# A change to a kernel

A Trainium2 kernel in raw Bass. Each change is traced through the code before it is run; then its result is given, and at the end why.

## The inputs

The reference program's inputs, by name, type and shape:

~~~text
L0_attn_query: float32 [1, 2048, 128]
L0_attn_gain: float32 []
L0_attn_w_q: float32 [128, 128]
L0_attn_w_k: float32 [128, 128]
L0_attn_w_v: float32 [128, 128]
L0_attn_w_o: float32 [128, 128]
L0_ffn_W_r: float32 [128, 128]
L0_ffn_W_k: float32 [128, 128]
L0_ffn_W_v: float32 [128, 128]
L0_ffn_mu_r: float32 [128]
L0_ffn_mu_k: float32 [128]
L1_attn_W1: float32 [128, 128]
L1_attn_b1: float32 [128]
L1_attn_W2: float32 [128, 16]
L1_attn_b2: float32 [16]
L1_attn_W3: float32 [128, 16]
L1_attn_b3: float32 [16]
L1_attn_Wl1: float32 [128, 128]
L1_attn_bl1: float32 [128]
L1_attn_Wl2: float32 [128, 128]
L1_attn_bl2: float32 [128]
L1_attn_Wf1: float32 [256, 128]
L1_attn_bf1: float32 [128]
L1_attn_Wf2: float32 [128, 128]
L1_attn_bf2: float32 [128]
L1_attn_state_init: float32 [1, 128, 16]
L1_attn_A: float32 [128, 16]
L1_ffn_w1_w: float32 [512, 128]
L1_ffn_w1_s: float32 [512]
L1_ffn_w2_w: float32 [512, 128]
L1_ffn_w2_s: float32 [512]
L1_ffn_h1_w: float32 [512, 512]
L1_ffn_h1_s: float32 [512]
L1_ffn_h2_w: float32 [512, 512]
L1_ffn_h2_s: float32 [512]
L1_ffn_w3_w: float32 [128, 512]
L1_ffn_w3_s: float32 [128]
~~~

## The kernel

This version passes the check below. Parts that the changes do not touch are left out, as marked.

~~~python
from contextlib import ExitStack
import numpy as np
import concourse.bass as bass
from concourse import mybir
F32 = mybir.dt.float32
F32R = mybir.dt.float32r
ALU = mybir.AluOpType
ACT = mybir.ActivationFunctionType
AX = mybir.AxisListType
P = 128
CH = 512
HEADS = 16
HD = P // HEADS
NS = 16
GN = 2
# ... lines 16 to 18 left out
LN_EXP = "natural_log_exp_and_others"
MU_R, MU_K, BL1, BL2, BF1, BF2, B1, S3, S1, S2, SH1, SH2, B23 = 0, 1, 2, 3, 4, 5, 6, 7, 8, 12, 16, 20, 24
# ... lines 21 to 23 left out
def build(nc, t, out):
    x_d = t["x"]
    out_d = out.rearrange("a (n p) c -> (a p) n c", p=P)
    T = x_d.shape[1]
    NCH = T // CH
    NT = T // P
    TPC = CH // P
    HID = t["w_mlp"].shape[2]
    KH = HID // P
# ... lines 33 to 35 left out
    with ctx:
        def sb(name, shape, dt=F32):
            return ctx.enter_context(nc.sbuf_tensor(name, shape, dt))
        def sem(name):
            return ctx.enter_context(nc.semaphore(name))
        ps = ctx.enter_context(nc.psum_tensor("ps", [P, 8, CH], F32))
        ident = sb("ident", [P, P])
        ones = sb("ones", [P, P])
        centre = sb("centre", [P, P])
        centre_r = sb("centre_r", [P, P], F32R)
        ones_n = sb("ones_n", [32, P])
        res_centre = sb("res_centre", [P, P])
# ... lines 48 to 54 stand in the diff
        wqk = sb("wqk", [P, 2, 2 * P], F32R)
        woT = sb("woT", [P, P])
        sm = sb("sm", [P, P])
        smax = sb("smax", [P, 1])
        ssum = sb("ssum", [P, 1])
        srec = sb("srec", [P, 1])
        prob = sb("prob", [P, P])
        u_sb = sb("u_sb", [P, P])
        mix = sb("mix", [P, P])
# ... lines 64 to 71 stand in the diff
        eps_ln = sb("eps_ln", [P, 1])
        h0sel = sb("h0sel", [96, NS, P], F32R)
        one_state = sb("one_state", [96, NS])
        amin = sb("amin", [P, NS])
        amax = sb("amax", [P, NS])
# ... lines 77 to 83 left out
        ss = sb("ss", [P, NCH * 2, 2, 2, HEADS])
        qkrec = sb("qkrec", [P, NCH * 2, 2, HEADS])
# ... lines 86 to 95 left out
        x1r, x1_f32 = sb_and_f32("x1r", T + 2)
        xr = sb("xr", [P, 2, T], F32R)
        bx1, bs1, bs2, bs3, bx2, bxt, bdl = [sb(n, [P, T]) for n in ("bx1", "bs1", "bs2", "bs3", "bx2", "bxt", "bdl")]
# ... lines 99 to 102 left out
        FILL = T // HID
# ... lines 104 to 106 left out
        vbuf = [b.rearrange("p (k n) -> p k n", k=GN)
                for b in (bx1[:, :], bx2[:, :], bs2[:, :], x1_f32[:, 0, 2:], x1_f32[:, 1, 2:],
                          bs1[:, :], bs3[:, :])]
        NB = len(vbuf)
        zmax = t_f32[:, 1, 0:2 * CH]
# ... lines 112 to 114 left out
        DELTA_BANK, SUM_BANK = 4, 6
        delta_ps = ps[:, DELTA_BANK:DELTA_BANK + 2, :]
        hbuf = [b[:, :].rearrange("p (k n) -> p k n", k=KH) for b in (bs2, bs1)]
        low_max = sb("low_max", [P, NLOW])
        low_any = sb("low_any", [P, 1])
        ld_x = [sem(f"ld_x{c}") for c in range(NCH)]
        ld_f = [sem(f"ld_f{j}") for j in range(NFILL)]
        ld_wa, ld_vec, ld_w0, ld_w1, ld_h0, stored = [
            sem(n) for n in ("ld_wa", "ld_vec", "ld_w0", "ld_w1", "ld_h0", "stored")]
        pads, ident_ok, mask_ok, consts = [sem(n) for n in ("pads", "ident_ok", "mask_ok", "consts")]
# ... lines 125 to 132 stand in the diff
            sem(n) for n in ("fill_hi0", "fill_hi", "fill_lo", "state_mask")]
        x_hi, x_lo, qk_mm, sq_ok, k_ok, ss_ok, nrm_ok, nrm_step, qn_ok = [
            sem(n) for n in ("x_hi", "x_lo", "qk_mm", "sq_ok", "k_ok", "ss_ok", "nrm_ok", "nrm_step", "qn_ok")]
        idle_mm = sem("idle_mm")
# ... lines 137 to 146 stand in the diff
        f1_mm, f1_ok, xt_mm, xt_ok, d_mm, d_min, d_exp, d_ln, d_ok, d_ps = [
            sem(n) for n in ("f1_mm", "f1_ok", "xt_mm", "xt_ok", "d_mm", "d_min", "d_exp", "d_ln",
                             "d_ok", "d_ps")]
        c_mm, c_full, c_hi, c_lo, bc_ok, bc_mm, w_ok, o2_ok = [
            sem(n) for n in ("c_mm", "c_full", "c_hi", "c_lo", "bc_ok", "bc_mm", "w_ok", "o2_ok")]
        e_t, e_v, e_zp, e_vp, e_da, e_ch0, e_ch1, e_p1, e_p, e_add, e_add_last, e_sum = [
            sem(n) for n in ("e_t", "e_v_dve", "e_z_pool", "e_v_pool", "e_da", "e_ch0", "e_ch1", "e_p1", "e_p", "e_add",
                             "e_add_last", "e_sum")]
# ... lines 155 to 162 stand in the diff
            sem(n) for n in ("o_mm", "o_y", "o_T", "o_st", "o_stat", "o_mv", "o_sd", "o_rs", "o_ok")]
        def cs(c):
            return slice(c * CH, (c + 1) * CH)
        def full(b):
            return b.bitcast(F32)
        def mm3(dst, w, xs, start=True, stop=True):
            nc.tensor.matmul(dst, w[0], xs[0], start=start, stop=False)
            nc.tensor.matmul(dst, w[0], xs[1], start=False, stop=False)
            return nc.tensor.matmul(dst, w[1], xs[0], start=False, stop=stop)
        def pair(w, *i):
            return w[(slice(None), *i, 0)], w[(slice(None), *i, 1)]
        def parts(b, c, shift=0):
            s = slice(c * CH + shift, (c + 1) * CH + shift)
            return b[:, 0, s], b[:, 1, s]
        def wait_split(eng, lo_sem, c):
            eng.wait_ge(lo_sem, c + 1)
        def v_on_pool(e, j):
            return j == 1 and e in (1, 2, 3, 5, 6, 9, 10, 11, 13)
        def v_by_dve(last):
            return sum(not v_on_pool(e, j) for e in range(last + 1) for j in range(GN))
        SOFTPLUS_TOP = 30.0
        def group_states(e):
            return [(e % NG) * GN + j for j in range(GN)]
# ... lines 186 to 198 left out
        OUT_BANK = 6
# ... lines 200 to 245 left out
        def _(pool):
# ... lines 247 to 277 left out
            def c_parts(c):
                pool.wait_ge(c_full, c + 1)
                g.tensor_copy(tr[0:96, 0, cs(c)], bs3[0:96, cs(c)]).then_inc(c_hi, 1)
                pool.wait_ge(c_hi, c + 1)
                g.tensor_tensor(tr[32:64, 0, cs(c)], bs3[32:64, cs(c)], full(tr[32:64, 0, cs(c)]),
                                ALU.subtract).then_inc(c_lo, 1)
                pool.wait_ge(c_lo, c + 1)
            def direct(c):
                pool.wait_ge(d_ok, c + 1)
                pool.wait_ge(w_ok, c + 1)
                g.tensor_tensor(bxt[:, cs(c)], bxt[:, cs(c)], bdl[:, cs(c)], ALU.mult).then_inc(o2_ok, 1)
            on_pool = [(e, j, n) for e in range(NE) for j, n in enumerate(group_states(e)) if v_on_pool(e, j)]
            def z_product(r):
# ... lines 291 to 293 left out
                if e >= NG:
                    pool.wait_ge(d_ok, NCH)
                else:
                    pool.wait_ge(d_ok, 2)
                g.tensor_scalar(zmax, bdl[:, pair_tokens(e)], amax[:, n:n + 1], 0.0, ALU.mult,
                                ALU.add).then_inc(e_zp, 1)
            def v_sum(r):
                e, j, n = on_pool[r]
                pool.wait_ge(e_zp, r + 1)
# ... lines 303 to 320 stand in the diff
                if r < len(on_pool) and on_pool[r][0] == e + 2:
                    z_product(r)
                    v_sum(r)
                    r += 1
                if e in POOL_ADDS:
                    pool.wait_ge(e_p, e + 1)
                    if e == NE - 2:
                        pool.wait_ge(x3_lo, 1)
                    b = vbuf[e % NB]
                    g.tensor_tensor(b[:, 0, :], b[:, 0, :], b[:, 1, :], ALU.add).then_inc(e_add, 1)
# ... lines 331 to 334 left out
            for i in range(NCH // 2):
# ... lines 336 to 346 left out
        def _(act):
# ... lines 348 to 357 left out
            a.activation(woT[:, :], ps[:, 7, 2 * P:3 * P], ACT.Copy).then_inc(woT_ok, 1)
            def head_sd(h):
                g0, g1 = NORM_GROUPS[h]
                act.wait_ge(ss_ok, g1)
                a.activation(ss[:, g0:g1], ss[:, g0:g1], ACT.Sqrt, scale=1.0 / HD).then_inc(nrm_ok, 1)
            for p in range(2 * NCH):
# ... lines 364 to 368 left out
                a.activation(k_sb[:, 2 * p:2 * p + 2, :], qk[:, :, 1, :], ACT.Copy).then_inc(k_ok, 1)
                if p == NCH + 1:
                    head_sd(0)
            head_sd(1)
            def state_weights(n0, n1):
                for n in range(n0, n1):
                    a.activation(h0sel[:, n, :], h0T[:, :], ACT.Copy, scale=one_state[:, n:n + 1]).then_inc(h0sel_ok, 1)
            act.wait_ge(h0f_ok, 3)
# ... lines 377 to 390 stand in the diff
            state_weights(9, 11)
            act.wait_ge(u_mm, 1)
            a.activation(u_sb[:, :], ps[:, 1, 0:P], ACT.Copy).then_inc(u_ok, 1)
            act.wait_ge(ld_w1, 16)
            a.activation(w1[:, :, 0, :], w1raw[:, :, :], ACT.Copy).then_inc(w1_hi, 1)
            def fill_high(f0, f1):
                act.wait_ge(ld_f[f0 // FILL], 16)
                a.activation(wf[:, f0:f1, 0, :], wf_raw[:, f0:f1, :], ACT.Copy).then_inc(fill_hi, 1)
            fill_high(*fill_span(1))
            def low_magnitude(j):
                f0, f1 = LOW_SPANS[j]
                act.wait_ge(fill_lo, f1)
                if j:
                    act.wait_ge(low_ok, j)
                a.activation(magnitudes[:, 0:(f1 - f0) * HID].rearrange("p (f c) -> p f c", c=HID),
                             full(wf[:, f0:f1, 1, :]), ACT.Abs, accum_out=low_max[:, j:j + 1]).then_inc(low_ok, 1)
            def square(mm_sem, sq_sem, c):
                act.wait_ge(mm_sem, c + 1)
                a.activation(bs1[:, cs(c)], ps[:, 4 + c, :], ACT.Square).then_inc(sq_sem, 1)
            def rstd_of(var_sem, ln_sem, rs_sem, c):
                act.wait_ge(var_sem, c + 1)
                a.activation(bs2[:, cs(c)], ps[:, c, :], ACT.Ln, bias=eps_ln[:, :]).then_inc(ln_sem, 1)
                act.wait_ge(ln_sem, c + 1)
                a.activation(bs2[:, cs(c)], bs2[:, cs(c)], ACT.Exp, scale=-0.5).then_inc(rs_sem, 1)
            square(y1_mm, y1_sq, 0)
            for c in range(NCH):
# ... lines 417 to 427 stand in the diff
                act.wait_ge(l1_mm, c + 1)
                a.activation(bs1[:, cs(c)], ps[:, 4 + c, :], ACT.Relu, bias=vec[:, BL1:BL1 + 1]).then_inc(l1_ok, 1)
            def layer2(c):
                act.wait_ge(l2_mm, c + 1)
                a.activation(bs3[:, cs(c)], ps[:, c, :], ACT.Tanh, bias=vec[:, BL2:BL2 + 1]).then_inc(l2_ok, 1)
            def fusion(c):
                act.wait_ge(f1_mm, c + 1)
                a.activation(bs1[:, cs(c)], ps[:, 4 + c, :], ACT.Relu, bias=vec[:, BF1:BF1 + 1]).then_inc(f1_ok, 1)
            def log_exp(c, count=1):
                s = slice(c * CH, (c + count) * CH)
                act.wait_ge(d_min, c + count)
                a.activation(bs1[:, s], bs1[:, s], ACT.Exp).then_inc(d_exp, count)
            def log_ln(c, count=1):
                s = slice(c * CH, (c + count) * CH)
# ... lines 442 to 462 stand in the diff
            rstd_of(y2_var, y2_ln, y2_rs, 3)
# ... lines 464 to 476 stand in the diff
                act.wait_ge(c_mm, c + count)
                s = slice(c * CH, (c + count) * CH)
                a.activation(bs3[0:96, s].rearrange("p (k n) -> p k n", n=CH), ps[0:96, c:c + count, :],
                             ACT.Identity, bias=vec[0:96, B23:B23 + 1]).then_inc(c_full, count)
            def state_t(e):
                if e == 0:
                    act.wait_ge(d_ok, 2)
                if e == 5:
                    act.wait_ge(d_ok, NCH)
                if e == 6:
                    act.wait_ge(c_lo, NCH)
                if e >= NB:
                    act.wait_ge(e_sum, 2 * (e - NB + 1))
                for j, n in enumerate(group_states(e)):
                    a.activation(vbuf[e % NB][:, j, :], bdl[:, pair_tokens(e)], ACT.Exp,
                                 scale=amin[:, n:n + 1]).then_inc(e_t, 1)
            def state_da(e):
                on_pool = (e + 1) * GN - v_by_dve(e)
# ... lines 495 to 497 left out
                a.activation(vbuf[e % NB][:, :, :], vbuf[e % NB][:, :, :], ACT.Exp, scale=-1.0, bias=1.0).then_inc(e_da, 1)
            def y3_square(c):
                act.wait_ge(e_sum, 2 * NG * (c // 2 + 1) - 1 + c % 2)
                a.activation(bdl[:, cs(c)], ps[:, SUM_BANK + c % 2, :], ACT.Square).then_inc(y3_sq, 1)
            def y3_log(c):
                act.wait_ge(y3_var, c + 1)
                a.activation(bdl[:, cs(c)], ps[:, VAR_BANK[c], :], ACT.Ln, bias=eps_ln[:, :]).then_inc(y3_ln, 1)
# ... lines 505 to 529 stand in the diff
                    state_t(e + 2)
                if e == NE - 1:
                    y3_log(0)
# ... lines 533 to 540 left out
            def norm_sd(i, k):
                act.wait_ge(o_mv, 2 * i + k + 1)
                a.activation(rstd[:, k, :], mv[:, k, :, 1], ACT.Sqrt, scale=1.0 / P, bias=eps_ln[:, :]).then_inc(o_sd, 1)
            act.wait_ge(e_sum, 2 * (NG + 2))
            for i in range(NCH // 2):
                for stage, s in ((0, S1), (1, SH1), (2, SH2)):
# ... lines 547 to 550 left out
                    for k in range(2):
# ... lines 552 to 555 left out
                        for o in range(KH):
# ... lines 557 to 560 left out
                            a.activation(hbuf[k][:, o, :], ring(mbank(i, stage, k, o)),
                                         ACT.Gelu if stage else ACT.Silu,
                                         scale=vec[:, s + o:s + o + 1]).then_inc(m_act, 1)
# ... lines 564 to 567 left out
            norm_sd(NCH // 2 - 1, 0)
            norm_sd(NCH // 2 - 1, 1)
        @block.vector
        def _(dve):
            v = nc.vector
            v.memset(ones[:, :], 1.0 / P).then_inc(o_ok, 1)
            dve.wait_ge(o_ok, 1)
            v.memset(ones_n[:, :], 1.0).then_inc(consts, 1)
            v.memset(full(x1r[:, :, 0:2]), 0.0).then_inc(consts, 1)
            v.memset(eps_ln[:, :], EPS_LN).then_inc(consts, 1)
            dve.wait_ge(ident_ok, 1)
            v.tensor_scalar(centre[:, :], ident[:, :], 1.0 / P, None, ALU.subtract).then_inc(consts, 1)
            dve.wait_ge(consts, 4)
            v.tensor_copy(centre_r[:, :], centre[:, :]).then_inc(consts, 1)
            v.tensor_scalar(res_centre[:, :], centre[:, :], float(res_gain), None, ALU.mult).then_inc(consts, 1)
            def x_high(c):
                dve.wait_ge(ld_x[c], 16)
                v.tensor_copy(xr[:, 0, cs(c)], bx2[:, cs(c)]).then_inc(x_hi, 1)
            def x_low(c):
                dve.wait_ge(x_hi, c + 1)
                v.tensor_tensor(xr[:, 1, cs(c)], bx2[:, cs(c)], full(xr[:, 0, cs(c)]), ALU.subtract).then_inc(x_lo, 1)
            dve.wait_ge(wnorm_ok, 5)
            v.tensor_scalar(wnorm[:, :], wnorm[:, :], float(np.sqrt(P) * EPS_MP), None, ALU.add).then_inc(wnorm_ok, 1)
            dve.wait_ge(wnorm_ok, 6)
            v.reciprocal(wnorm[:, :], wnorm[:, :]).then_inc(wnorm_ok, 1)
            dve.wait_ge(wnorm_ok, 7)
            dve.wait_ge(ld_vec, 16)
            v.tensor_scalar(wnorm[:, :], wnorm[:, :], gain, None, ALU.mult).then_inc(wnorm_ok, 1)
# ... lines 596 to 602 stand in the diff
            v.tensor_tensor(wqk[:, 1, :], ps[:, 7, 0:2 * P], full(wqk[:, 0, :]), ALU.subtract).then_inc(wqk_lo, 1)
            for c in range(1, NCH):
                x_high(c)
                x_low(c)
            def centre_output_weights():
                dve.wait_ge(woT_ok, 1)
                v.tensor_reduce(mrow[:, :], woT[:, :], AX.X, ALU.add).then_inc(wo_step, 1)
                dve.wait_ge(wo_step, 1)
                v.tensor_scalar(mrow[:, :], mrow[:, :], 1.0 / P, None, ALU.mult).then_inc(wo_step, 1)
                dve.wait_ge(wo_step, 2)
                v.tensor_scalar(woT[:, :], woT[:, :], mrow[:, :], None, ALU.subtract).then_inc(wo_step, 1)
            def head_norms(h):
                s = slice(*NORM_GROUPS[h])
                dve.wait_ge(nrm_ok, h + 1)
                v.tensor_scalar(ss[:, s], ss[:, s], EPS_MP, None, ALU.add).then_inc(nrm_step, 1)
                dve.wait_ge(nrm_step, 3 * h + 1)
                v.tensor_tensor(qkrec[:, s], ss[:, s, :, 0, :], ss[:, s, :, 1, :], ALU.mult).then_inc(nrm_step, 1)
# ... lines 620 to 647 left out
            def fill_low(f):
                if f < FILL:
                    dve.wait_ge(fill_hi0, f + 1)
                else:
                    dve.wait_ge(fill_hi, max(1, f - 2 * FILL + 2))
                v.tensor_tensor(wf[:, f, 1, :], wf_raw[:, f, :], full(wf[:, f, 0, :]),
                                ALU.subtract).then_inc(fill_lo, 1)
            fill_low(0)
            dve.wait_ge(sc_mm, 1)
            dve.wait_ge(mask_ok, 2)
            v.scalar_tensor_tensor(sm[:, :], ps[:, 0, 0:P], float(1.0 / np.sqrt(T)), mask[:, :], ALU.mult,
                                   ALU.add).then_inc(sm_ok, 1)
# ... lines 660 to 664 left out
            v.tensor_scalar(prob[:, :], prob[:, :], srec[:, :], None, ALU.mult).then_inc(prob_ok, 1)
            dve.wait_ge(m_mm, 1)
            dve.wait_ge(consts, 6)
            v.scalar_tensor_tensor(mix[:, :], ps[:, 2, 0:P], float(out_gain), res_centre[:, :], ALU.mult,
                                   ALU.add).then_inc(mix_ok, 1)
            dve.wait_ge(mix_ok, 1)
# ... lines 671 to 678 stand in the diff
            v.tensor_scalar(amax[:, :], amat[:, :], 0.0, None, ALU.max).then_inc(a_ok, 1)
            for f in range(1, 5):
                fill_low(f)
            def state_weights(n0, n1):
                for n in range(n0, n1):
                    v.tensor_scalar(h0sel[:, n, :], h0T[:, :], one_state[:, n:n + 1], None, ALU.mult).then_inc(h0sel_dve, 1)
            def split(full_sem, hi_sem, lo_sem, full_buf, dst, c):
                hi, lo = dst(c)
                dve.wait_ge(full_sem, c + 1)
# ... lines 688 to 701 stand in the diff
            def gate(c):
                dve.wait_ge(v_mm, c + 1)
                dve.wait_ge(th_ok, c + 1)
# ... lines 705 to 730 stand in the diff
                                ALU.min).then_inc(d_min, 1)
            def step_size(c):
                dve.wait_ge(d_ln, c + 1)
                v.scalar_tensor_tensor(bdl[:, cs(c)], ps[:, D_BANK[c], :], vec[:, B1:B1 + 1], bs1[:, cs(c)],
                                       ALU.add, ALU.max).then_inc(d_ok, 1)
            def c_times_b(c):
                dve.wait_ge(c_full, c + 1)
                v.scalar_tensor_tensor(products[:, cs(c)], ps[96:128, c, :], vec[96:128, B23:B23 + 1],
                                       bs3[0:32, cs(c)], ALU.add, ALU.mult).then_inc(bc_ok, 1)
# ... lines 740 to 747 stand in the diff
                        v.scalar_tensor_tensor(tile, delta_ps, amax[:, n:n + 1], tile, ALU.mult,
                                               ALU.add).then_inc(e_v, 1)
            def state_p_second(e):
                dve.wait_ge(e_da, e + 1)
                dve.wait_ge(e_ch1, e + 1)
                half = vbuf[e % NB][:, 1, :].rearrange("p (k n) -> p k n", n=CH)
                v.tensor_tensor(half, half, ps[:, 2:4, :], ALU.mult).then_inc(e_p1, 1)
            def state_p_first(e):
                dve.wait_ge(e_ch0, e + 1)
                half = vbuf[e % NB][:, 0, :].rearrange("p (k n) -> p k n", n=CH)
                v.tensor_tensor(half, half, ps[:, 0:2, :], ALU.mult).then_inc(e_p, 1)
            def state_p(e):
                state_p_second(e)
                state_p_first(e)
# ... lines 762 to 764 left out
            def x3(c):
                dve.wait_ge(y3_rs, c + 1)
                v.tensor_tensor(bxt[:, cs(c)], bxt[:, cs(c)], bdl[:, cs(c)], ALU.mult).then_inc(x3_ok, 1)
# ... lines 768 to 801 stand in the diff
                    state_v(NG)
                if e + 2 < NE and e != NG - 2:
                    state_v(e + 2)
                if e == NE - 1:
                    x3(0)
                state_p(e)
# ... lines 808 to 812 left out
            v.tensor_tensor(b[:, 0, :], b[:, 0, :], b[:, 1, :], ALU.add).then_inc(e_add_last, 1)
            x3(1)
            def mlp_tiles(i, stage, k):
                def gate_tile(o):
                    dve.wait_ge(m_act, mtile(i, stage, k, o) + 1)
                    v.scalar_tensor_tensor(hbuf[k][:, o, :], ring(mbank(i, stage, k, o) + 1),
                                           vec[:, S2 + o:S2 + o + 1], hbuf[k][:, o, :], ALU.mult,
# ... lines 820 to 883 left out
            last = NCH // 2 - 1
# ... lines 885 to 891 left out
        def _(pe):
            m = nc.tensor
            def keep_busy(bank, count):
                for _ in range(count):
                    last = m.matmul(ps[:, bank, P:2 * P], ones[:, :], ones[:, :], start=True, stop=True)
# ... lines 897 to 901 left out
            for i in range(3):
                last = m.transpose(ps[:, 7, i * P:(i + 1) * P], wa[:, i, :], ident[:, :])
# ... lines 904 to 906 left out
            for p in range(2 * NCH):
# ... lines 908 to 910 left out
                for h in range(2):
                    tok = slice((2 * p + h) * P, (2 * p + h + 1) * P)
                    last = mm3(ps[:, p, h * 2 * P:(h + 1) * 2 * P], (xr[:, 0, tok], xr[:, 1, tok]),
# ... lines 914 to 917 left out
            for n in range(NT):
# ... lines 919 to 921 left out
                last = m.matmul(ps[:, 0, 0:P], q_sb[:, n, :], k_sb[:, n, :], start=(n == 0), stop=(n == NT - 1))
# ... lines 923 to 931 left out
            def over_channels(src_sem, dst_sem, w, buf, bank, c):
                pe.wait_ge(src_sem, c + 1)
                m.matmul(ps[:, bank + c, :], w[:, :], buf[:, cs(c)], start=True, stop=True).then_inc(dst_sem, 1)
            def y1(c):
                mm3(ps[:, 4 + c, :], (mixr[:, 0, :], mixr[:, 1, :]), parts(xr, c)).then_inc(y1_mm, 1)
            def y1_variance(c):
                over_channels(y1_sq, y1_var, ones, bs1, 0, c)
            pe.wait_ge(mix_ok, 3)
            pe.wait_ge(consts, 6)
            pe.wait_ge(o_ok, 1)
            y1(0)
            for c in range(1, NCH):
# ... lines 944 to 958 stand in the diff
                over_channels(y2_sq, y2_var, ones, bs1, 0, c)
            def layer1(c):
                wait_split(pe, x2_lo, c)
                mm3(ps[:, 4 + c, :], pair(w1, 0), parts(xr, c)).then_inc(l1_mm, 1)
            def layer2(c):
                pe.wait_ge(l1_ok, c + 1)
                m.matmul(ps[:, c, :], w1raw[:, 1, :], bs1[:, cs(c)], start=True, stop=True).then_inc(l2_mm, 1)
            def fusion_input(c):
                pe.wait_ge(l1_ok, c + 1)
                mm3(ps[:, 4 + c, :], pair(w1, 2), parts(xr, c), stop=False)
            def fusion(c):
                pe.wait_ge(l2_ok, c + 1)
                m.matmul(ps[:, 4 + c, :], w1raw[:, 3, :], bs3[:, cs(c)], start=False, stop=True).then_inc(f1_mm, 1)
            def transformed(c):
                pe.wait_ge(f1_ok, c + 1)
                m.matmul(ps[:, c, :], w1raw[:, 4, :], bs1[:, cs(c)], start=True, stop=True).then_inc(xt_mm, 1)
            def step_input(c):
                pe.wait_ge(xt_ok, c + 1)
                m.matmul(ps[:, D_BANK[c], :], w1raw[:, 5, :], bxt[:, cs(c)], start=True, stop=True).then_inc(d_mm, 1)
            def c_and_b(c):
                pe.wait_ge(xt_ok, c + 1)
                m.matmul(ps[:, c, :], w1raw[:, 6, :], bxt[:, cs(c)], start=True, stop=True).then_inc(c_mm, 1)
# ... lines 981 to 983 left out
            def state_ch(e, j):
                for k in range(2):
                    last = m.matmul(ps[:, 2 * j + k, :], h0sel[:, group_states(e)[j], :],
# ... lines 987 to 993 left out
            def state_sum(e):
# ... lines 995 to 999 left out
                for k in range(2):
# ... lines 1001 to 1004 left out
                    for j in range(1 if added else GN):
                        last = m.matmul(ps[:, SUM_BANK + k, :], centre[:, :],
                                        vbuf[e % NB][:, j, k * CH:(k + 1) * CH], start=(e % NG == 0 and j == 0),
                                        stop=(e % NG == NG - 1 and (added or j == GN - 1)))
                    last.then_inc(e_sum, 1)
# ... lines 1010 to 1015 left out
                m.matmul(ps[:, VAR_BANK[c], :], ones[:, :], bdl[:, cs(c)], start=True, stop=True).then_inc(y3_var, 1)
            def delta_copy(c):
                pe.wait_ge(d_ok, c + 1)
# ... lines 1019 to 1078 stand in the diff
            pe.wait_ge(c_lo, 2)
            pe.wait_ge(w_ok, NCH)
            state_ch(0, 1)
            pe.wait_ge(low_flag, 1)
            state_ch(0, 0)
            def scan():
                for e in range(NE - 1):
                    if e == NG - 1:
                        pe.wait_ge(c_lo, NCH)
# ... lines 1088 to 1091 left out
                    if e == NG - 3:
                        delta_copy(2)
                        delta_copy(3)
# ... lines 1095 to 1105 left out
            def product(low_weights, dst, f, wo, x, start=True, stop=True):
                m.matmul(dst, wf[:, f, 0, wo], x[0], start=start, stop=False)
                last = m.matmul(dst, wf[:, f, 0, wo], x[1], start=False, stop=stop and not low_weights)
                if low_weights:
                    last = m.matmul(dst, wf[:, f, 1, wo], x[0], start=False, stop=stop)
                return last
            def gated(low_weights, i, k, tiles):
                wait_split(pe, x3_lo, 2 * i + k)
                for o in tiles:
                    wo = slice(o * P, (o + 1) * P)
                    for f in range(2):
                        b = mbank(i, 0, k, o) + f
                        wait_bank(pe, b)
                        last = product(low_weights, ring(b), f, wo, parts(lr, 2 * i + k))
                    last.then_inc(mlp_mm, 1)
            def hidden(low_weights, i, stage, k, tiles):
                src = slot[(2 * stage - 2 + k) % 3]
                for o in tiles:
                    b = mbank(i, stage, k, o)
                    wait_bank(pe, b)
                    for kk in range(KH):
                        if o == 0:
                            wait_low(pe, mtile(i, stage - 1, k, kk))
                        last = product(low_weights, ring(b), 3 + (stage - 1) * KH + kk,
# ... lines 1130 to 1132 left out
            def output(low_weights, i, k):
# ... lines 1134 to 1138 left out
                for kk in range(KH):
                    wait_low(pe, mtile(i, 2, k, kk))
                    last = product(low_weights, ps[:, OUT_BANK + k, :], 2, slice(kk * P, (kk + 1) * P),
                                   (src[:, 0, kk, :], src[:, 1, kk, :]), start=(kk == 0), stop=(kk == KH - 1))
                last.then_inc(o_mm, 1)
            def token_major(i, k):
                pe.wait_ge(o_y, 2 * i + k + 1)
                for n in range(TPC):
                    last = m.transpose(ps[:, OUT_BANK + k, n * P:(n + 1) * P],
# ... lines 1148 to 1251 left out
~~~

## The check

Each version is built for the chip and then run in the instruction-level simulator with its race detector on. The run must end, and the outputs must be finite and agree with the reference within bounds. A version can fail by a data race, a semaphore race, a deadlock, NaN or inf, wrong values, a read of memory that it has not written, or a refusal by the build. The simulator fills memory that was never written with NaN and refuses most reads of bytes that still belong to an earlier tile.

## Change 1, to the kernel above

~~~diff
--- before.py
+++ after.py
@@ -48,7 +48,6 @@
         mask = sb("mask", [P, P])
         vec = sb("vec", [P, NSMALL])
         amat, gain = vec[:, A_COL:A_COL + NS], vec[:, GAIN_COL:GAIN_COL + 1]
-        mu1 = sb("mu1", [P, 2])
         wa = sb("wa", [P, 4, P])
         wss = sb("wss", [P, 4])
         wnorm = sb("wnorm", [P, 4])
@@ -64,8 +63,6 @@
         mrow = sb("mrow", [P, 1])
         mixr = sb("mixr", [P, 2, P], F32R)
         w0raw = sb("w0raw", [P, 3, P])
-        w0f = sb("w0f", [P, 5, P])
-        w0 = sb("w0", [P, 5, 2, P], F32R)
         w1 = sb("w1", [P, 7, 2, P], F32R)
         h0T = sb("h0T", [96, P])
         h0hi = sb("h0hi", [96, P], F32R)
@@ -125,8 +122,7 @@
         wnorm_ok, wo_step, ws_ok, wT_mm, wqk_hi, wqk_lo, woT_ok = [
             sem(n) for n in ("wnorm_ok", "wo_step", "ws_ok", "wT_mm", "wqk_hi",
                              "wqk_lo", "woT_ok")]
-        mu1_ok, w0f_ok, w0_hi, w0_lo, w1_hi, w1_lo = [
-            sem(n) for n in ("mu1_ok", "w0f_ok", "w0_hi", "w0_lo", "w1_hi", "w1_lo")]
+        w1_hi, w1_lo = [sem(n) for n in ("w1_hi", "w1_lo")]
         h0f_ok, h0sel_ok, h0sel_dve, a_ok = [
             sem(n) for n in ("h0f_ok", "h0sel_ok", "h0sel_dve", "a_ok")]
         fill_hi0, fill_hi, fill_lo, state_mask = [
@@ -137,10 +133,10 @@
         sc_mm, sm_ok, smax_ok, exp_ok, srec_ok, prob_ok, u_mm, u_ok, m_mm, mix_ok = [
             sem(n) for n in ("sc_mm", "sm_ok", "smax_ok", "exp_ok", "srec_ok", "prob_ok", "u_mm", "u_ok", "m_mm",
                              "mix_ok")]
-        y1_mm, y1_sq, y1_var, y1_ln, y1_rs, x1_ok, x1_hi = [
-            sem(n) for n in ("y1_mm", "y1_sq", "y1_var", "y1_ln", "y1_rs", "x1_ok", "x1_hi")]
-        rk_mm, th_ok, relu_ok, k2_ok, v_mm, p_ok, y2_ok, y2_mm, y2_sq, y2_var, y2_ln, y2_rs = [
-            sem(n) for n in ("rk_mm", "th_ok", "relu_ok", "k2_ok", "v_mm", "p_ok", "y2_ok", "y2_mm", "y2_sq",
+        y1_mm, y1_sq, y1_var, y1_ln, y1_rs, x1_ok, step_ok, mixed = [
+            sem(n) for n in ("y1_mm", "y1_sq", "y1_var", "y1_ln", "y1_rs", "x1_ok", "step_ok", "mixed")]
+        key_mm, rec_mm, th_ok, relu_ok, k2_ok, v_mm, p_ok, y2_ok, y2_mm, y2_sq, y2_var, y2_ln, y2_rs = [
+            sem(n) for n in ("key_mm", "rec_mm", "th_ok", "relu_ok", "k2_ok", "v_mm", "p_ok", "y2_ok", "y2_mm", "y2_sq",
                              "y2_var", "y2_ln", "y2_rs")]
         x2_ok, x2_hi, l1_mm, l1_ok, l2_mm, l2_ok = [
             sem(n) for n in ("x2_ok", "x2_hi", "l1_mm", "l1_ok", "l2_mm", "l2_ok")]
@@ -155,8 +151,7 @@
         y3_sq, y3_cp, y3_var, y3_ln, y3_rs, x3_ok, x3_hi = [
             sem(n) for n in ("y3_sq", "y3_copy", "y3_var", "y3_ln", "y3_rs", "x3_ok", "x3_hi")]
         low_ok, low_mm, low_flag = [sem(n) for n in ("low_ok", "low_mm", "low_flag")]
-        x1_lo, x2_lo, x3_lo = [
-            sem(n) for n in ("x1_lo", "x2_lo", "x3_lo")]
+        x2_lo, x3_lo = [sem(n) for n in ("x2_lo", "x3_lo")]
         mlp_mm, m_act, m_full, m_hi, m_lo_p, m_lo_v = [
             sem(n) for n in ("mlp_mm", "mlp_act", "mlp_full", "mlp_hi", "mlp_lo_pool", "mlp_lo_dve")]
         o_mm, o_y, o_T, o_st, o_stat, o_mv, o_sd, o_rs, o_ok = [
@@ -303,18 +298,16 @@
                 pool.wait_ge(e_t, GN * e + j + 1)
                 g.tensor_tensor(vbuf[e % NB][:, j, :], vbuf[e % NB][:, j, :], zmax, ALU.add).then_inc(e_vp, 1)
             c_parts(0)
+            c_parts(1)
             pool.wait_ge(a_ok, 2)
             z_product(0)
             direct(0)
+            v_sum(0)
             pool.wait_ge(o2_ok, 1)
-            c_parts(1)
-            v_sum(0)
+            c_parts(2)
+            c_parts(3)
             z_product(1)
-            pool.wait_ge(e_zp, 2)
-            c_parts(2)
             direct(1)
-            pool.wait_ge(o2_ok, 2)
-            c_parts(3)
             v_sum(1)
             r = 2
             for e in range(NE - 1):
@@ -377,14 +370,6 @@
             state_weights(0, 4)
             head_sd(2)
             act.preload_act_table_set(LN_EXP)
-            act.wait_ge(mu1_ok, 1)
-            act.wait_ge(ld_w0, 16)
-            for i, (j, sc) in enumerate(((0, vec[:, MU_R:MU_R + 1]), (0, mu1[:, 0:1]), (1, vec[:, MU_K:MU_K + 1]),
-                                         (1, mu1[:, 1:2]))):
-                a.activation(w0f[:, i, :], w0raw[:, j, :], ACT.Copy, scale=sc).then_inc(w0f_ok, 1)
-            a.activation(w0f[:, 4, :], w0raw[:, 2, :], ACT.Copy).then_inc(w0f_ok, 1)
-            act.wait_ge(w0f_ok, 5)
-            a.activation(w0[:, :, 0, :], w0f[:, :, :], ACT.Copy).then_inc(w0_hi, 1)
             state_weights(4, 9)
             act.wait_ge(smax_ok, 1)
             a.activation(prob[:, :], sm[:, :], ACT.Exp, bias=smax[:, :], accum_out=ssum[:, :]).then_inc(exp_ok, 1)
@@ -417,11 +402,14 @@
                 if c + 1 < NCH:
                     square(y1_mm, y1_sq, c + 1)
                 rstd_of(y1_var, y1_ln, y1_rs, c)
-            def feed_forward(c):
-                act.wait_ge(rk_mm, c + 1)
+            def receptance(c):
+                act.wait_ge(rec_mm, c + 1)
                 act.wait_ge(y1_var, c + 1)
                 a.activation(bs1[:, cs(c)], ps[:, c, :], ACT.Tanh, scale=0.5).then_inc(th_ok, 1)
+            def key_relu(c):
+                act.wait_ge(key_mm, c + 1)
                 a.activation(bs2[:, cs(c)], ps[:, 4 + c, :], ACT.Relu).then_inc(relu_ok, 1)
+            def key_square(c):
                 act.wait_ge(relu_ok, c + 1)
                 a.activation(bs3[:, cs(c)], bs2[:, cs(c)], ACT.Square).then_inc(k2_ok, 1)
             def layer1(c):
@@ -442,21 +430,26 @@
                 act.wait_ge(d_exp, c + count)
                 a.activation(bs1[:, s], bs1[:, s], ACT.Ln, bias=1.0).then_inc(d_ln, count)
             act.preload_act_table(ACT.Tanh)
-            feed_forward(0)
+            receptance(0)
+            key_relu(0)
+            key_relu(1)
+            key_square(0)
+            receptance(1)
+            key_square(1)
             low_magnitude(0)
-            fill_high(2 * FILL, 2 * FILL + 1)
-            feed_forward(1)
-            low_magnitude(1)
-            fill_high(2 * FILL + 1, 2 * FILL + 2)
-            feed_forward(2)
-            fill_high(2 * FILL + 2, 2 * FILL + 3)
-            feed_forward(3)
-            act.preload_act_table_set(LN_EXP)
+            receptance(2)
+            key_relu(2)
+            key_relu(3)
+            key_square(2)
+            key_square(3)
+            receptance(3)
             square(y2_mm, y2_sq, 0)
             square(y2_mm, y2_sq, 1)
+            act.preload_act_table_set(LN_EXP)
             rstd_of(y2_var, y2_ln, y2_rs, 0)
             square(y2_mm, y2_sq, 2)
             rstd_of(y2_var, y2_ln, y2_rs, 1)
+            fill_high(2 * FILL, 2 * FILL + 1)
             square(y2_mm, y2_sq, 3)
             rstd_of(y2_var, y2_ln, y2_rs, 2)
             layer1(0)
@@ -464,13 +457,15 @@
             layer1(1)
             act.preload_act_table(ACT.Tanh)
             layer2(0)
+            layer2(1)
             layer1(2)
+            low_magnitude(1)
+            fusion(0)
+            fill_high(2 * FILL + 1, 2 * FILL + 2)
+            fusion(1)
+            layer1(3)
             low_magnitude(2)
-            layer2(1)
-            layer1(3)
-            fusion(0)
             layer2(2)
-            fusion(1)
             layer2(3)
             act.preload_act_table_set(LN_EXP)
             def c_copy(c, count=1):
@@ -505,25 +500,28 @@
             def y3_rstd(c):
                 act.wait_ge(y3_ln, c + 1)
                 a.activation(bdl[:, cs(c)], bdl[:, cs(c)], ACT.Exp, scale=-0.5).then_inc(y3_rs, 1)
-            low_magnitude(3)
             log_exp(0)
-            c_copy(0)
+            fill_high(2 * FILL + 2, 2 * FILL + 3)
             log_ln(0)
             log_exp(1)
+            c_copy(0)
             log_ln(1)
             c_copy(1)
             act.wait_ge(a_ok, 2)
+            fusion(2)
             state_t(0)
-            fusion(2)
             state_t(1)
             fusion(3)
+            c_copy(2)
+            low_magnitude(3)
+            c_copy(3)
             state_t(2)
-            c_copy(2)
-            c_copy(3)
+            log_exp(2)
+            log_ln(2)
             state_da(0)
-            log_exp(2, 2)
+            log_exp(3)
+            log_ln(3)
             state_t(3)
-            log_ln(2, 2)
             state_da(1)
             for e in range(2, NE):
                 if e + 2 < NE:
@@ -596,7 +594,6 @@
             dve.wait_ge(wnorm_ok, 8)
             for i in range(4):
                 v.tensor_scalar(wa[:, i, :], wa[:, i, :], wnorm[:, i:i + 1], None, ALU.mult).then_inc(ws_ok, 1)
-            v.tensor_scalar(mu1[:, :], vec[:, MU_R:MU_R + 2], -1.0, 1.0, ALU.mult, ALU.add).then_inc(mu1_ok, 1)
             x_high(0)
             x_low(0)
             dve.wait_ge(wqk_hi, 1)
@@ -671,8 +668,6 @@
             v.tensor_copy(mixr[:, 0, :], mix[:, :]).then_inc(mix_ok, 1)
             dve.wait_ge(mix_ok, 2)
             v.tensor_tensor(mixr[:, 1, :], mix[:, :], full(mixr[:, 0, :]), ALU.subtract).then_inc(mix_ok, 1)
-            dve.wait_ge(w0_hi, 1)
-            v.tensor_tensor(w0[:, :, 1, :], w0f[:, :, :], full(w0[:, :, 0, :]), ALU.subtract).then_inc(w0_lo, 1)
             dve.wait_ge(w1_hi, 1)
             v.tensor_tensor(w1[:, :, 1, :], w1raw[:, :, :], full(w1[:, :, 0, :]), ALU.subtract).then_inc(w1_lo, 1)
             v.tensor_scalar(amin[:, :], amat[:, :], 0.0, None, ALU.min).then_inc(a_ok, 1)
@@ -688,14 +683,33 @@
                 v.tensor_copy(hi, full_buf[:, cs(c)]).then_inc(hi_sem, 1)
                 dve.wait_ge(hi_sem, c + 1)
                 v.tensor_tensor(lo, full_buf[:, cs(c)], full(hi), ALU.subtract).then_inc(lo_sem, 1)
-            for c in range(NCH):
+            def shifted(i, c, shift):
+                return x1_f32[:, i, c * CH + shift:(c + 1) * CH + shift]
+            def first_input(c):
                 dve.wait_ge(y1_rs, c + 1)
-                v.tensor_tensor(bx1[:, cs(c)], ps[:, 4 + c, :], bs2[:, cs(c)], ALU.mult).then_inc(x1_ok, 1)
-                split(x1_ok, x1_hi, x1_lo, bx1, lambda c: parts(x1r, c, 2), c)
-                if c == 0:
-                    state_weights(11, 12)
-                if c == 1:
-                    fill_low(5)
+                v.tensor_tensor(shifted(0, c, 2), ps[:, 4 + c, :], bs2[:, cs(c)], ALU.mult).then_inc(x1_ok, 1)
+            def token_step(c):
+                dve.wait_ge(x1_ok, c + 1)
+                v.tensor_tensor(bx2[:, cs(c)], shifted(0, c, 2), shifted(0, c, 1), ALU.subtract).then_inc(step_ok, 1)
+            def token_mix(c, mu, dst):
+                dve.wait_ge(step_ok, c + 1)
+                v.scalar_tensor_tensor(dst, bx2[:, cs(c)], vec[:, mu:mu + 1], shifted(0, c, 1), ALU.mult,
+                                       ALU.add).then_inc(mixed, 1)
+            def mixes(c):
+                token_mix(c, MU_K, bx1[:, cs(c)])
+                token_mix(c, MU_R, shifted(1, c, 2))
+            first_input(0)
+            token_step(0)
+            mixes(0)
+            first_input(1)
+            first_input(2)
+            token_step(1)
+            mixes(1)
+            first_input(3)
+            token_step(2)
+            mixes(2)
+            token_step(3)
+            mixes(3)
             def transformed(c):
                 dve.wait_ge(xt_mm, c + 1)
                 v.tensor_scalar(bxt[:, cs(c)], ps[:, c, :], vec[:, BF2:BF2 + 1], None, ALU.add).then_inc(xt_ok, 1)
@@ -705,26 +719,25 @@
                 v.scalar_tensor_tensor(bs1[:, cs(c)], bs1[:, cs(c)], 1.0, ps[:, c, :], ALU.add,
                                        ALU.mult).then_inc(p_ok, 1)
                 dve.wait_ge(p_ok, c + 1)
-                v.scalar_tensor_tensor(bs3[:, cs(c)], bs1[:, cs(c)], 0.5, bx1[:, cs(c)], ALU.mult,
+                v.scalar_tensor_tensor(bs3[:, cs(c)], bs1[:, cs(c)], 0.5, shifted(0, c, 2), ALU.mult,
                                        ALU.add).then_inc(y2_ok, 1)
             def second_input(c):
                 dve.wait_ge(y2_rs, c + 1)
                 v.tensor_tensor(bx2[:, cs(c)], ps[:, 4 + c, :], bs2[:, cs(c)], ALU.mult).then_inc(x2_ok, 1)
                 split(x2_ok, x2_hi, x2_lo, bx2, lambda c: parts(xr, c), c)
             gate(0)
+            gate(1)
+            state_weights(11, 12)
+            gate(2)
+            gate(3)
+            state_weights(12, 14)
+            second_input(0)
+            second_input(1)
+            fill_low(5)
+            second_input(2)
             fill_low(6)
             fill_low(7)
-            gate(1)
-            gate(2)
-            fill_low(8)
-            gate(3)
-            second_input(0)
-            second_input(1)
-            second_input(2)
             second_input(3)
-            fill_low(9)
-            fill_low(10)
-            state_weights(12, NS)
             def bounded(c):
                 dve.wait_ge(d_mm, c + 1)
                 v.tensor_scalar(bs1[:, cs(c)], ps[:, D_BANK[c], :], vec[:, B1:B1 + 1], SOFTPLUS_TOP, ALU.add,
@@ -740,8 +753,9 @@
             def weighted(c):
                 dve.wait_ge(bc_mm, c + 1)
                 v.tensor_tensor(bxt[:, cs(c)], bxt[:, cs(c)], ps[:, c, :], ALU.mult).then_inc(w_ok, 1)
-            def state_v(e):
-                for j, n in enumerate(group_states(e)):
+            def state_v(e, group=range(GN)):
+                for j in group:
+                    n = group_states(e)[j]
                     if not v_on_pool(e, j):
                         dve.wait_ge(e_t, GN * e + j + 1)
                         tile = vbuf[e % NB][:, j, :].rearrange("p (k n) -> p k n", n=CH)
@@ -768,34 +782,40 @@
                 split(x3_ok, x3_hi, x3_lo, bxt, lambda c: parts(lr, c), c)
             transformed(0)
             transformed(1)
+            fill_low(8)
             bounded(0)
+            fill_low(9)
             bounded(1)
+            state_weights(14, NS)
+            step_size(0)
             c_times_b(0)
-            step_size(0)
             step_size(1)
+            fill_low(10)
             c_times_b(1)
-            weighted(0)
             dve.wait_ge(a_ok, 2)
             dve.wait_ge(d_ps, 2)
-            state_v(0)
+            state_v(0, range(1))
+            transformed(2)
+            weighted(0)
+            state_v(0, range(1, GN))
+            state_v(1)
+            transformed(3)
+            c_times_b(2)
+            bounded(2)
+            c_times_b(3)
             weighted(1)
-            transformed(2)
-            transformed(3)
-            state_v(1)
-            c_times_b(2)
-            c_times_b(3)
+            bounded(3)
+            weighted(2)
+            weighted(3)
             dve.wait_ge(low_mm, 1)
             v.tensor_reduce(low_any[:, :], ps[:, FLAG_BANK, 0:NLOW], AX.X, ALU.add).then_inc(low_flag, 1)
-            bounded(2)
-            weighted(2)
-            weighted(3)
-            bounded(3)
             state_v(2)
+            step_size(2)
             state_p(0)
             state_v(3)
-            step_size(2)
+            state_p_second(1)
             step_size(3)
-            state_p(1)
+            state_p_first(1)
             for e in range(2, NE):
                 if e == NG - 1:
                     dve.wait_ge(d_ps, NCH)
@@ -944,15 +964,17 @@
                 y1(c)
                 y1_variance(c - 1)
             y1_variance(NCH - 1)
-            def rk(c):
-                wait_split(pe, x1_lo, c)
-                for bank, w in ((c, 0), (4 + c, 2)):
-                    mm3(ps[:, bank, :], pair(w0, w), parts(x1r, c, 2), stop=False)
-                    last = mm3(ps[:, bank, :], pair(w0, w + 1), parts(x1r, c, 1), start=False)
-                last.then_inc(rk_mm, 1)
+            def key(c):
+                pe.wait_ge(mixed, 2 * c + 1)
+                m.matmul(ps[:, 4 + c, :], w0raw[:, 1, :], bx1[:, cs(c)], start=True, stop=True).then_inc(key_mm, 1)
+            def receptance(c):
+                pe.wait_ge(mixed, 2 * c + 2)
+                m.matmul(ps[:, c, :], w0raw[:, 0, :], x1_f32[:, 1, c * CH + 2:(c + 1) * CH + 2], start=True,
+                         stop=True).then_inc(rec_mm, 1)
             def value(c):
                 pe.wait_ge(k2_ok, c + 1)
-                m.matmul(ps[:, c, :], w0f[:, 4, :], bs3[:, cs(c)], start=True, stop=True).then_inc(v_mm, 1)
+                pe.wait_ge(th_ok, c + 1)
+                m.matmul(ps[:, c, :], w0raw[:, 2, :], bs3[:, cs(c)], start=True, stop=True).then_inc(v_mm, 1)
             def y2(c):
                 over_channels(y2_ok, y2_mm, centre, bs3, 4, c)
             def y2_variance(c):
@@ -1019,60 +1041,64 @@
                 if c >= 2:
                     pe.wait_ge(e_v, v_by_dve(NG - 1))
                 m.matmul(ps[:, DELTA_BANK + c % 2, :], ident[:, :], bdl[:, cs(c)], start=True, stop=True).then_inc(d_ps, 1)
-            pe.wait_ge(w0_lo, 1)
-            rk(0)
-            rk(1)
-            rk(2)
+            pe.wait_ge(ld_w0, 16)
+            key(0)
+            receptance(0)
+            key(1)
+            receptance(1)
+            key(2)
             value(0)
-            rk(3)
+            receptance(2)
+            value(1)
+            key(3)
+            receptance(3)
             y2(0)
-            value(1)
+            y2(1)
             value(2)
+            value(3)
             y2_variance(0)
-            y2(1)
-            value(3)
+            y2_variance(1)
             y2(2)
-            y2_variance(1)
             y2(3)
             y2_variance(2)
             pe.wait_ge(w1_lo, 1)
             layer1(0)
             y2_variance(3)
+            layer1(1)
             fusion_input(0)
-            layer1(1)
             layer2(0)
             fusion_input(1)
+            layer2(1)
             layer1(2)
-            layer2(1)
             fusion(0)
+            fusion(1)
+            layer2(2)
             layer1(3)
-            layer2(2)
-            fusion(1)
             transformed(0)
+            transformed(1)
             layer2(3)
-            transformed(1)
             step_input(0)
+            fusion_input(2)
+            step_input(1)
             c_and_b(0)
-            step_input(1)
-            fusion_input(2)
+            fusion(2)
             c_and_b(1)
+            delta_copy(0)
+            fusion_input(3)
+            delta_copy(1)
+            transformed(2)
             b_times_c(0)
-            delta_copy(0)
-            delta_copy(1)
-            fusion_input(3)
-            fusion(2)
             fusion(3)
+            c_and_b(2)
+            transformed(3)
+            step_input(2)
+            c_and_b(3)
             b_times_c(1)
-            transformed(2)
-            transformed(3)
-            c_and_b(2)
-            c_and_b(3)
             pe.wait_ge(low_ok, NLOW)
             pe.wait_ge(w_ok, 1)
             m.matmul(ps[:, FLAG_BANK, 0:NLOW], ones[:, :], low_max[:, :], start=True, stop=True).then_inc(low_mm, 1)
-            step_input(2)
+            step_input(3)
             b_times_c(2)
-            step_input(3)
             b_times_c(3)
             pe.wait_ge(h0sel_ok, 11)
             pe.wait_ge(h0sel_dve, NS - 11)
~~~

### Trace

1. Hunks in order.
- `mu1`, `w0f`, `w0` and their semaphores go, as do `x1_hi` and `x1_lo`. `step_ok`, `mixed`, `key_mm` and `rec_mm` come in, and `rk_mm` goes.
- Pool: `c_parts(1)` to `c_parts(3)` move earlier, and two waits (`e_zp` 2, `o2_ok` 2) go.
- ACT: the w0 scaling block goes. `feed_forward` splits into `receptance`, `key_relu` and `key_square`. `fill_high`, `low_magnitude`, `fusion`, `c_copy` and `log_*` are reordered.
- DVE: x1 is written in fp32 into `x1_f32[:, 0]`. The token mixes go to `bx1` and `x1_f32[:, 1]` through `bx2`. `gate`, `fill_low`, `state_v` and `step_size` are reordered.
- PE: `rk` becomes two single fp32 matmuls per chunk on banks c and 4+c. `value` uses `w0raw[:, 2]`. The later order is changed.

2. Arithmetic. `token_step` gives x − prev. `token_mix` gives mu·(x − prev) + prev = mu·x + (1 − mu)·prev, which is what the four scaled weight blocks summed to. `w0raw[:, 0]` pairs with `MU_R` into bank c (Tanh); `w0raw[:, 1]` pairs with `MU_K` into bank 4+c (Relu). The roles match the old `((c, 0), (4 + c, 2))`.

3. First reads of x1. For c=0, shift 1 covers columns 1..512. Column 1 comes from `v.memset(full(x1r[:, :, 0:2]), 0.0)`, and DVE itself waits on `consts` 4, which includes it. For c=1, columns 513..1024 need column 513 from `first_input(0)`; `dve.wait_ge(x1_ok, 2)` covers it. For c=3, `x1_ok` 4 covers everything. `first_input(2)` may raise `x1_ok` before `token_step(1)` waits, but all increments come from one queue, which the Trainium skill calls strict FIFO for VectorE. Every read has its writer.

4. Does `bx2` lose x too early? Its printed earlier readers are `x_high` and `x_low`, on DVE itself, and the wait for `x1_ok` in `token_step` covers them, since `first_input` comes after them on DVE. `second_input(c)` overwrites `bx2` only after `y2_rs`, long after the mixes. No printed reader elsewhere sees the overwrite.

5. `mixed` counts: mixes(0) gives 1 and 2, mixes(1) 3 and 4, mixes(3) 7 and 8. `key(c)` waits 2c+1 and `receptance(c)` waits 2c+2; `MU_K` is issued first. The counts agree. `ld_w0` is now waited on by PE directly, which replaces the ACT wait. Both operands are F32 in SBUF and the output is one bank of 512 columns, so the matmuls are legal.

6. Banks in that stage. `key(c)` overwrites 4+c after `first_input(c)` read it, ordered by `mixed`. `receptance(c)` overwrites bank c after the y1 Ln, through `y1_ln`, `y1_rs` and `x1_ok`. `value(3)` overwrites bank 3 while Tanh could still read it; the added `pe.wait_ge(th_ok, c + 1)` closes that. `y2(c)` on bank 4+c follows `relu_ok`, `k2_ok`, `v_mm`, `y2_ok`.

7. SBUF reuse there. `key_relu(c)` writes `bs2` after `key_mm`, hence after `first_input(c)` read it. `receptance(c)` overwrites `bs1` after `y1_var`. `gate` writes `bs3` after `v_mm`, when `value` has read it, and now takes its residual from `shifted(0, c, 2)`. `state_t(0)` writes `bx1`, and `state_t(3)` and `state_t(4)` write the x1 planes, long after those readers.

8. Transitive waits lost with the w0 block. DVE `state_weights` needs `h0T`; formerly `w0_hi` implied `act.wait_ge(h0f_ok, 3)`. `dve.wait_ge(w1_hi, 1)` remains, and ACT raises it later than that wait. ACT's knowledge of DVE through `mu1_ok` is replaced by `smax_ok` before any `vec` bias use.

9. Progress, gate stage. ACT runs receptance(0), relu 0 and 1, square 0, receptance(1), square 1. PE runs key(2), value(0), receptance(2), value(1), key(3), receptance(3), y2(0). value(1) needs `k2_ok` 2 and `th_ok` 2, both ahead on ACT. y2(0) and y2(1) need gates 0 and 1, which need only `v_mm` 2. No cycle.

10. `low_magnitude(0)` now stands before `receptance(2)`, and DVE has only f=0..4 done (`fill_lo` 5); f=5 waits behind `second_input(1)`. Is `LOW_SPANS[0][1]` at most 5? That table is left out. The old order bounds the second span's end by 8, because `fill_low(8)` followed gate(2), so a first span of at most five is natural but unproven.

11. The other spans. `low_magnitude(1)` needs at most 8; `fill_low(7)` precedes `second_input(3)` and needs only `fill_hi` 1. `low_magnitude(2)` follows `layer1(3)`: f=8 and f=9 need `fill_hi` 2 and 3, raised earlier on ACT, and `bounded(0)` needs `step_input(0)`, which PE reaches with `l1_ok` 4. So `fill_lo` reaches 10, enough for a third of four spans over eleven. `low_magnitude(3)` needs f=10, after `step_size(1)` and `c_times_b(0)`, whose ACT parts come earlier.

12. `low_magnitude(3)` now runs after c_copy(2), hence possibly beside Pool's `c_parts` and `z_product` writes and after `bdl` chunks 0 and 1. Does `magnitudes` share those bytes? Its definition is left out, so nothing printed shows a clash.

13. Middle stage. PE: fusion(2) needs `l2_ok` 3; delta_copy(0) and delta_copy(1) need `d_ok` 1 and 2; transformed(2) needs ACT fusion(2), which precedes `state_t(0)`. DVE `state_v(0, range(1))` waits `e_t` 1 and `d_ps` 2, then transformed(2) waits `xt_mm` 3; both are reachable. ACT fusion(3) needs PE fusion(3), behind `b_times_c(0)` with `bc_ok` 1. c_copy(3) needs c_and_b(3), which needs `xt_ok` 4 from DVE after state_v(1); state_t(1) was issued before. No cycle.

14. Tail. bounded(3) needs step_input(3), behind `low_ok` NLOW and `w_ok` 1: low_magnitude(3) and weighted(0) are already passed. `h0sel_dve`: 11, 12–13 and 14–15 make 5 = NS − 11. state_ch(0, ·) needs `w_ok` 4 and `low_flag`, both before state_p(0) on DVE. Delta banks 4 and 5 are overwritten after ACT fusion(0) and fusion(1) read them.

15. Pool. c_parts(1) needs `c_full` 2; v_sum(0) needs `e_t` 4 from state_t(1), before ACT's fusion(3). c_parts(3) needs `c_full` 4, which waits on nothing later on Pool. The removed `e_zp` 2 is waited inside v_sum(1). direct(1) still waits `w_ok` 2.

16. step_size(3) now follows state_p_second(1), which needs `e_ch1` 2 from PE. If state_sum(0) waited on `d_ok` 4 before state_ch(1, 1), that would be a cycle; the order inside `scan` is left out. The split into second and first leaves the needed matmul the earlier one.

17. Weighing. Every printed chain closes. The riskiest new access is `value(3)` over the Tanh input in bank 3, closed by `pe.wait_ge(th_ok, c + 1)`. Residual risk sits in the unseen `LOW_SPANS`, the place of `magnitudes`, and the scan order: a deadlock or a data race if any differs. A pass is the forecast.

Verdict before the run: it passes the check (chance of passing: 70 in 100).

### Result

The version read memory that it had not written, or went out of bounds.

~~~text
RuntimeError: Attempt to read data for sbuf tensor x1r_f32_52 (id: 50) accessed memory that's potentially conflicting with
  - x1r (line 38, 
~~~

## Trying a fix

The message, cut after `x1r (line 38, `, says that a read through `x1r_f32_52`, printed as `x1_f32`, met bytes that conflict with `x1r`. The two are names for one buffer, and the simulator tells them apart. With c=0 and shift=1, `shifted(0, 0, 1)` covers columns 1 to 512. `first_input(0)` writes columns 2 to 513 through `x1_f32`, but column 1 is written only by `v.memset(full(x1r[:, :, 0:2]), 0.0)`, through `x1r`. So `token_step(0)` meets the conflict first, and `token_mix` for chunk 0 would repeat it. The change set it off by moving these reads from `parts(x1r, c, 1)` to `x1_f32`; the order through `consts` is sound. The repair must write the padding through the name that reads it. Changing the memset does so once; no other printed access names `x1r` any more.

~~~diff
--- before.py
+++ after.py
@@ -572,5 +572,5 @@
             dve.wait_ge(o_ok, 1)
             v.memset(ones_n[:, :], 1.0).then_inc(consts, 1)
-            v.memset(full(x1r[:, :, 0:2]), 0.0).then_inc(consts, 1)
+            v.memset(x1_f32[:, :, 0:2], 0.0).then_inc(consts, 1)
             v.memset(eps_ln[:, :], EPS_LN).then_inc(consts, 1)
             dve.wait_ge(ident_ok, 1)
~~~

The padding and the chunk data now come through `x1_f32`, so the columns that `token_step(0)` and `token_mix` read have one owner. The bytes, the zero value, the queue place and the `consts` count are unchanged, and no space is added. The risk is a fault that the early stop hid: the place of `magnitudes` under the later `low_magnitude(3)`, the `LOW_SPANS` table and the order inside `scan` rest on left-out lines. A pass is more likely than not. Chance of passing: 68 in 100.

The patched version passed the check.

The run confirms that writing the padding through `x1_f32` clears the refusal and that no second fault shows in the check; the patched version was not run on a chip. The same zeros go to the same bytes at the same queue place, so the program does what it did before, and what changes is the name that the check sees as owner. No order is added and no part of the change is given up.

## Why change 1 failed

The rule that decides the case is that bytes belong to the tensor name that last wrote them, even where two names share one memory; it comes from the message and the check's text. Before the change the padding was written as `x1r`, and PE's `rk` read it as `parts(x1r, c, 1)`, under that same name.

On a chip the failing version would likely be unharmed: the memset and the read are both on VectorE, and `dve.wait_ge(consts, 4)` needs the three memsets that raise `consts` and the subtraction that makes `centre`, so the zeros have landed.

The trace in hindsight. Step 3 went wrong. It found the exact bytes, "Column 1 comes from `v.memset(full(x1r[:, :, 0:2]), 0.0)`", and closed with "Every read has its writer". It checked the order and not the name. `sb_and_f32` returning two values, next to `def full(b): return b.bitcast(F32)` for a mere cast, pointed to two tensors over one memory, though its definition is left out. Step 17 carried the error on: its residual risks left out the reads moved to `x1_f32`, and its forecast of a pass was wrong.

In the printed lines of the kernel before the change, `x1_f32` was used only in the later `vbuf` tiles, which start at column 2 and whose first accesses in `state_t` are writes, so nothing printed read the padding under that name.

The deadlock doubts of steps 10 and 16 and the overlap doubt of step 12 were left open; the patched version keeps those orders and passes the check.

To carry over. When a change moves reads from one tensor name to another over the same memory, check that every byte read, padding columns included, was last written under the new name, not only that it was written earlier.
